# A change to a kernel

A Trainium2 kernel in Tile for eight cores. Each change is traced through the code before it is run; then its result is given, and at the end why.

## The inputs

From the reference program:

~~~python
kernel_name = 'mk_adaln_d1_jaxref_r4_47b42b'
~~~

The reference program's inputs, by name, type and shape, before any split over the cores:

~~~text
L0_attn_input_: bfloat16 [4, 512, 512]
L0_attn_in_proj_w: bfloat16 [3136, 512]
L0_attn_conv1d_weight: bfloat16 [2048, 1, 4]
L0_attn_conv1d_bias: bfloat16 [2048]
L0_attn_z_bias: bfloat16 [1024]
L0_attn_D: bfloat16 [64]
L0_attn_out_proj_w: bfloat16 [512, 1024]
L0_ffn_weight: bfloat16 [512, 512]
L0_ffn_bias: bfloat16 [512]
L0_c: bfloat16 [4, 512]
L0_wmod: bfloat16 [512, 3072]
~~~

## The kernel

This version passes the check below.

~~~python
import numpy as np
import ml_dtypes
import concourse.bass as bass
import concourse.tile as tile
from concourse import mybir
from concourse.libnrt import ArmIdentity
from concourse.kernels.custom_comms.operand import get_peer_info
F32 = mybir.dt.float32
BF = mybir.dt.bfloat16
AF = mybir.ActivationFunctionType
OP = mybir.AluOpType
ET = mybir.EngineType
NARMS = 128
BIG = 1.0e30
def input_shard_spec():
    ab = ("core_a", "core_b")
    return {
        "L0_attn_input_": (ab, None, None),
        "L0_c": (ab, None),
    }
I32 = mybir.dt.int32
def _consts():
    bf = ml_dtypes.bfloat16
    i = np.arange(128)
    same = (i[:, None] // 64) == (i[None, :] // 64)
    tri = ((i[:, None] <= i[None, :]) & same).astype(np.float32)
    striu = ((i[:, None] > i[None, :]) & same).astype(np.float32)
    ind = np.zeros((128, 2, 128), np.float32)
    ind[:64, 0, :] = 1.0
    ind[64:, 1, :] = 1.0
    f32c = np.concatenate([tri, striu, ind.reshape(128, 256)], axis=1)
    ohe = np.zeros((64, 4, 128), np.float32)
    for g in range(4):
        for m in range(128):
            ohe[(m // 16) * 4 + g, g, m] = -1.0
            ohe[32 + (m // 16) * 4 + g, g, m] = -1.0
    roh = np.zeros((16, 8, 64), np.float32)
    for r in range(16):
        roh[r, r % 8, :] = 1.0
    lc = np.zeros((68, 2, 64), np.float32)
    for k in range(64):
        lc[k, :, k + 1:] = 0.0
        for z in range(64):
            if z > k:
                lc[k, :, z] = -BIG
    for cp in range(2):
        for hl in range(2):
            lc[64 + cp * 2 + hl, cp, :] = -1.0
    roh = np.repeat(roh[:, :, None, :], 16, axis=2)
    return f32c.astype(bf), ohe.reshape(64, 512).astype(bf), roh.reshape(16, 8192).astype(bf), lc.reshape(68, 128).astype(bf)
def kernel(tc, ins, outs):
    nc = tc.nc
    x_d = ins["L0_attn_input_"]
    w_d = ins["L0_attn_in_proj_w"]
    cw_d = ins["L0_attn_conv1d_weight"]
    cb_d = ins["L0_attn_conv1d_bias"]
    zb_d = ins["L0_attn_z_bias"]
    D_d = ins["L0_attn_D"]
    wo_d = ins["L0_attn_out_proj_w"]
    wf_d = ins["L0_ffn_weight"]
    fb_d = ins["L0_ffn_bias"]
    c_d = ins["L0_c"]
    wm_d = ins["L0_wmod"]
    out_d = outs[0]
    f32c_np, ohe_np, roh_np, lc_np = _consts()
    f32c_d = nc.inline_tensor(f32c_np)
    ohe_d = nc.inline_tensor(ohe_np)
    roh_d = nc.inline_tensor(roh_np)
    lc_d = nc.inline_tensor(lc_np)
    scr = nc.dram_tensor("s_scr", (64, 512), BF)
    par_s = nc.sync.partition_id() % 2
    par_g = nc.gpsimd.partition_id() % 2
    par_p = nc.tensor.partition_id() % 2
    ds = bass.ds
    arms = [ArmIdentity(k, n=NARMS) for k in range(NARMS)]
    by_logical = {a.logical: a for a in arms}
    groups = [list(range(8))]
    def peer(arm, r):
        base = arm.logical - arm.logical % 8
        return get_peer_info(arm.pa, by_logical[base + r].pa)
    from contextlib import ExitStack
    with ExitStack() as es:
        sb = es.enter_context(tc.sbuf_pool(name="sb", bufs=1))
        wk = es.enter_context(tc.sbuf_pool(name="wk", bufs=2))
        ek = es.enter_context(tc.sbuf_pool(name="ek", bufs=5))
        el = es.enter_context(tc.sbuf_pool(name="el", bufs=8))
        ps = es.enter_context(tc.psum_pool(name="ps", bufs=8))
        rg = sb.tile([128, 2, 4, 128], BF, name="rg")
        fin = sb.tile([128, 8, 2, 512], BF, name="fin")
        cc = es.enter_context(tc.collective(replica_groups=groups, shared_outs=[rg[:], fin[:]], sems=5))
        es.enter_context(tc.manual_schedule(engines={ET.PE, ET.Activation, ET.DVE, ET.SP, ET.Pool}))
        def pf(name):
            return ps.tile([128, 512], F32, name=name, tag="b")
        def pb(name):
            return ps.tile([128, 1024], BF, name=name, tag="b")
        V, A, G = nc.vector, nc.scalar, nc.gpsimd
        x = sb.tile([128, 4, 512], BF, name="x", tag="m_x")
        x_v = x_d[0].rearrange("(t p) d -> p t d", p=128)
        cT = sb.tile([128, 4], BF, name="cT")
        A.dma_start(out=cT[:], in_=c_d[0].rearrange("(k p) -> p k", p=128))
        nc.sync.dma_start(out=x[:, 0:2], in_=x_v[:, 0:2])
        nc.sync.dma_start(out=x[:, 2:4], in_=x_v[:, 2:4])
        wn = sb.tile([128, 12, 512], BF, name="wn", tag="m_wn")
        wdt = sb.tile([32, 512], BF, name="wdt")
        def wload(dst, base, blocks, step):
            nc.sync.dma_start(
                out=dst,
                in_=w_d[ds(base + par_s * step, blocks * 128), :].rearrange("(b p) d -> p b d", p=128),
            )
        wm1 = sb.tile([128, 4, 1024], BF, name="wm1", tag="m_w1")
        wm_v = wm_d.rearrange("(k p) e -> p k e", p=128)
        nc.sync.dma_start(out=wm1[:, 0:2], in_=wm_v[:, 0:2, 0:1024])
        nc.sync.dma_start(out=wm1[:, 2:4], in_=wm_v[:, 2:4, 0:1024])
        wload(wn[:, 4:6, :], 1024, 2, 256)
        wload(wn[:, 6:8, :], 1536, 2, 256)
        nc.sync.dma_start(out=wdt[:], in_=w_d[ds(3072 + par_s * 32, 32), :])
        cw = sb.tile([128, 8, 4], BF, name="cw")
        cbt = sb.tile([128, 8], BF, name="cbt")
        zbt = sb.tile([128, 4], BF, name="zbt")
        regions = ((0, 4, 0, 512), (4, 2, 1024, 256), (6, 2, 1536, 256))
        for (o, n, base, step) in regions:
            nc.sync.dma_start(out=cbt[:, o:o + n],
                              in_=cb_d[ds(base + par_s * step, n * 128)].rearrange("(b p) -> p b", p=128))
        f32c = sb.tile([128, 512], BF, name="f32c")
        nc.sync.dma_start(out=f32c[:], in_=f32c_d[:, :])
        tri = f32c[:, 0:128]
        striu = f32c[:, 128:256]
        wload(wn[:, 0:4, :], 0, 4, 512)
        wload(wn[:, 8:12, :], 2048, 4, 512)
        R = sb.tile([84, 8, 16, 64], BF, name="R")
        L = sb.tile([84, 16, 128], BF, name="L")
        nc.sync.dma_start(out=R[68:84].rearrange("p h a s -> p (h a s)"), in_=roh_d[:, :])
        nc.sync.dma_start(out=L[0:68], in_=lc_d[:, :].unsqueeze(1).to_broadcast([68, 16, 128]))
        ohe_t = sb.tile([64, 4, 128], BF, name="ohe")
        nc.sync.dma_start(out=ohe_t[:].rearrange("p g m -> p (g m)"), in_=ohe_d[:, :])
        ident = sb.tile([128, 128], BF, name="ident")
        G.memset(ident[:], 1.0)
        G.affine_select(out=ident[:], in_=ident[:], pattern=[[-1, 128]], compare_op=OP.is_equal,
                        fill=0.0, base=0, channel_multiplier=1)
        eps = sb.tile([128, 1], F32, name="eps")
        dmy = sb.tile([128, 1], F32, name="dmy")
        G.memset(eps[:], 1e-5)
        for (o, n, base, step) in regions:
            G.dma_start(out=cw[:, o:o + n, :],
                        in_=cw_d[ds(base + par_g * step, n * 128), 0, :].rearrange("(b p) k -> p b k", p=128))
        raw = sb.tile([128, 8, 515], BF, name="raw", tag="m_raw")
        G.memset(raw[:, :, 0:3], 0.0)
        dg = sb.tile([128, 12, 128], BF, name="dg")
        DGI = {5: 0, 7: 1, 3: 2}
        VCONV = (4, 6, 0)
        SCONV = (1, 2)
        def rfill(a):
            G.tensor_copy(out=R[0:64, a:a + 4].rearrange("k h a s -> k (h a) s"),
                          in_=ident[0:64, 0:64].unsqueeze(1).to_broadcast([64, 64, 64]))
        rfill(0)
        cwf = sb.tile([128, 8, 4], F32, name="cwf")
        G.tensor_copy(out=cwf[:], in_=cw[:])
        cbf = sb.tile([128, 8], F32, name="cbf")
        G.tensor_copy(out=cbf[:], in_=cbt[:])
        rfill(4)
        G.dma_start(out=zbt[:], in_=zb_d[ds(par_g * 512, 512)].rearrange("(b p) -> p b", p=128))
        Db = sb.tile([128, 32], BF, name="Db")
        G.dma_start(out=Db[:], in_=D_d[ds(par_g * 32, 32)].partition_broadcast(128))
        fbt = sb.tile([128, 4], BF, name="fbt")
        G.dma_start(out=fbt[:], in_=fb_d[:].rearrange("(b p) -> p b", p=128))
        for o in (5, 7, 3):
            G.affine_select(
                out=dg[:, DGI[o] * 4:DGI[o] * 4 + 4, :],
                in_=cw[:, o:o + 1, :].rearrange("p b k -> p (b k)").unsqueeze(2).to_broadcast([128, 4, 128]),
                pattern=[[0, 4], [-1, 128]], compare_op=OP.is_equal, fill=0.0, base=0,
                channel_multiplier=1,
            )
        zbf = sb.tile([128, 4], F32, name="zbf")
        G.tensor_copy(out=zbf[:], in_=zbt[:])
        Xp = sb.tile([128, 4, 16, 64], BF, name="Xp")
        wmg = sb.tile([128, 4, 1024], BF, name="wmg", tag="m_g")
        won = sb.tile([128, 2, 4, 512], BF, name="won")
        wo_v = wo_d.rearrange("(b p) e -> p b e", p=128)
        wfn = sb.tile([128, 4, 512], BF, name="wfn")
        xm = sb.tile([128, 2, 512], BF, name="xm")
        def wg(i):
            nc.sync.dma_start(out=wmg[:, :, i * 512:(i + 1) * 512], in_=wm_v[:, :, 1024 + i * 1536:1536 + i * 1536])
        def late1():
            nc.sync.dma_start(out=wfn[:], in_=wf_d.rearrange("(b p) e -> p b e", p=128))
            nc.sync.dma_start(out=won[:, 0], in_=wo_v[:, :, ds(par_s * 512, 512)])
        def late2():
            nc.sync.dma_start(out=won[:, 1], in_=wo_v[:, :, ds((1 - par_s) * 512, 512)])
            for r in range(2):
                nc.sync.dma_start(out=xm[:, r, :], in_=x_d[0, ds(r * 256 + par_s * 128, 128), :])
        scT = sb.tile([128, 4], BF, name="scT")
        A.activation(out=scT[:], in_=cT[:], func=AF.Silu)
        def warm(n, w=128):
            junk = pf("junk")
            for _ in range(n):
                nc.tensor.matmul(junk[:, 0:w], lhsT=ident[:], rhs=ident[:, 0:w], start=True, stop=True)
        A.activation(out=dmy[:], in_=eps[:], func=AF.Sqrt)
        st1 = sb.tile([128, 4, 6], F32, name="st1")
        mv1 = sb.tile([128, 4, 2], F32, name="mv1")
        sd1 = sb.tile([128, 4], F32, name="sd1")
        rs1 = sb.tile([128, 4], F32, name="rs1")
        nm1 = sb.tile([128, 1], F32, name="nm1")
        xn = sb.tile([128, 4, 512], BF, name="xn", tag="m_xn")
        def xnorm(t):
            V.tensor_scalar(out=xn[:, t, :], in0=x[:, t, :], scalar1=mv1[:, t, 0:1], scalar2=rs1[:, t:t + 1],
                            op0=OP.subtract, op1=OP.mult)
        for tp in range(2):
            for t in (2 * tp, 2 * tp + 1):
                V.bn_stats(out=st1[:, t, :], in_=x[:, t, :])
            if tp == 1:
                V.reciprocal(out=rs1[:, 0:2], in_=sd1[:, 0:2])
            for t in (2 * tp, 2 * tp + 1):
                V.bn_aggr(out=mv1[:, t, :], in_=st1[:, t, :])
            A.activation(out=sd1[:, 2 * tp:2 * tp + 2], in_=mv1[:, 2 * tp:2 * tp + 2, 1], func=AF.Sqrt, bias=eps[:])
        V.scalar_tensor_tensor(out=nm1[:], in0=mv1[:, 1, 0:1], scalar=-1.0, in1=rs1[:, 1:2], op0=OP.mult, op1=OP.mult)
        xnorm(0)
        A.activation(out=xn[:, 1, :], in_=x[:, 1, :], func=AF.Identity, scale=rs1[:, 1:2], bias=nm1[:])
        V.reciprocal(out=rs1[:, 2:4], in_=sd1[:, 2:4])
        xnorm(2)
        xnorm(3)
        def evac(eng, out, in_):
            if eng is A:
                A.copy(out=out, in_=in_)
            else:
                V.tensor_copy(out=out, in_=in_)
        WT = sb.tile([128, 4, 1536], BF, name="WT")
        wtd = sb.tile([128, 4, 32], BF, name="wtd")
        def wtrans(bp, eng):
            tps = pb("wtps")
            v = tps[:].rearrange("p (b k q) -> p b k q", b=2, k=4)
            for b2 in range(2):
                for k in range(4):
                    nc.tensor.transpose(v[:, b2, k, :], wn[:, bp * 2 + b2, k * 128:(k + 1) * 128], ident[:])
            if eng is None:
                return v
            evac(eng, WT[:, :, bp * 256:(bp + 1) * 256].rearrange("p k (b q) -> p b k q", b=2), v)
        def wdt_trans():
            tpd = pb("wtps")
            vd = tpd[:, 0:128].rearrange("p (k q) -> p k q", k=4)
            for k in range(4):
                nc.tensor.transpose(vd[:, k, :], wdt[:, k * 128:(k + 1) * 128], ident[0:32, 0:32])
            A.copy(out=wtd[:], in_=vd)
        mps = pf("mps")
        def mods1(ks):
            for k in ks:
                for j in range(8):
                    nc.tensor.matmul(mps[:, j:j + 1], lhsT=wm1[:, k, j * 128:(j + 1) * 128], rhs=scT[:, k:k + 1],
                                     start=(k == 0 and j == 0), stop=(k == 3), skip_group_check=True)
        jk = pf("junk")
        nc.tensor.matmul(jk[0:64, 0:64], lhsT=ident[:, ds(par_p, 64)], rhs=ident[:, 0:64], start=True, stop=True)
        warm(104, 48)
        mods1((0, 1))
        warm(10)
        def hot(n):
            junk = pf("junk")
            for _ in range(n):
                nc.tensor.matmul(junk[:], lhsT=ident[:], rhs=WT[:, 0, 0:512], start=True, stop=True)
        hv = []
        def htrans(tp):
            tps = pb("hps")
            v = tps[:].rearrange("p (t k q) -> p t k q", t=2, k=4)
            hv.append(v)
            for t2 in range(2):
                for k in range(4):
                    nc.tensor.transpose(v[:, t2, k, :], xn[:, tp * 2 + t2, k * 128:(k + 1) * 128], ident[:])
        htrans(0)
        mods1((2, 3))
        htrans(1)
        mod1 = sb.tile([128, 8], F32, name="mod1")
        V.tensor_copy(out=mod1[:, 0:4], in_=mps[:, 0:4])
        V.tensor_scalar(out=mod1[:, 4:8], in0=mps[:, 4:8], scalar1=1.0, scalar2=None, op0=OP.add)
        hT = sb.tile([128, 4, 512], BF, name="hT", tag="m_h")
        for tp in range(2):
            for k in range(4):
                o = hT[:, k, tp * 256:(tp + 1) * 256].rearrange("p (t q) -> p t q", t=2)
                if tp == 1 and k < 3:
                    A.activation(out=o, in_=hv[tp][:, :, k, :], func=AF.Identity, scale=mod1[:, 4 + k:5 + k],
                                 bias=mod1[:, k:k + 1])
                else:
                    V.tensor_scalar(out=o, in0=hv[tp][:, :, k, :], scalar1=mod1[:, 4 + k:5 + k],
                                    scalar2=mod1[:, k:k + 1], op0=OP.mult, op1=OP.add)
        warm(6)
        wdt_trans()
        wtrans(2, V)
        wt3 = wtrans(3, None)
        dt = sb.tile([128, 4, 32], F32, name="dt")
        dtf = dt[:].rearrange("p t h -> p (t h)")
        def dtcalc():
            dps = pf("dps")
            dpv = dps[:, 0:128].rearrange("p (t h) -> p t h", t=4)
            for t in range(4):
                for k in range(4):
                    nc.tensor.matmul(dpv[:, t, :], lhsT=hT[:, k, t * 128:(t + 1) * 128], rhs=wtd[:, k, :],
                                     start=(k == 0), stop=(k == 3))
            A.activation(out=dtf, in_=dps[:, 0:128], func=AF.Softplus)
            A.activation(out=dmy[:], in_=eps[:], func=AF.Exp)
        vacc = {}
        cv = sb.tile([128, 8, 512], BF, name="cv")
        zs = sb.tile([128, 4, 512], BF, name="zs")
        bs = cv[:, 4:6, :]
        cs = cv[:, 6:8, :]
        pj = {}
        def proj(e):
            pj[e] = p1 = pf("p1")
            for k in range(4):
                nc.tensor.matmul(p1[:], lhsT=WT[:, k, e * 128:(e + 1) * 128], rhs=hT[:, k, :], start=(k == 0), stop=(k == 3))
        def take(e):
            p1 = pj[e]
            if e >= 8:
                A.activation(out=zs[:, e - 8, :], in_=p1[:], func=AF.Silu, bias=zbf[:, e - 8:e - 7])
            elif e in VCONV:
                acc = ek.tile([128, 512], F32, name="acc")
                A.activation(out=acc[:], in_=p1[:], func=AF.Identity, scale=cwf[:, e, 3:4], bias=cbf[:, e:e + 1])
                vacc[e] = acc
            else:
                A.copy(out=raw[:, e, 3:515], in_=p1[:])
        def vconv(e):
            if e in SCONV:
                acc = vacc[e] = ek.tile([128, 512], F32, name="acc")
                V.tensor_scalar(out=acc[:], in0=raw[:, e, 3:515], scalar1=cwf[:, e, 3:4], scalar2=cbf[:, e:e + 1],
                                op0=OP.mult, op1=OP.add)
                for k in (0, 1, 2):
                    V.scalar_tensor_tensor(out=acc[:], in0=raw[:, e, k:k + 512], scalar=cwf[:, e, k:k + 1],
                                           in1=acc[:], op0=OP.mult, op1=OP.add)
                return
            acc = vacc[e]
            for d in (1, 2, 3):
                V.scalar_tensor_tensor(out=acc[:, d:512], in0=pj[e][:, 0:512 - d], scalar=cwf[:, e, 3 - d:4 - d],
                                       in1=acc[:, d:512], op0=OP.mult, op1=OP.add)
        def conv(e):
            pj[e] = p2 = pf("p2")
            for k in range(4):
                nc.tensor.matmul(p2[:], lhsT=dg[:, DGI[e] * 4 + k, :], rhs=raw[:, e, k:k + 512], start=(k == 0), stop=(k == 3))
        def silu(e):
            if e in vacc:
                A.activation(out=cv[:, e, :], in_=vacc[e][:], func=AF.Silu)
            else:
                A.activation(out=cv[:, e, :], in_=pj[e][:], func=AF.Silu, bias=cbf[:, e:e + 1])
        dt2 = sb.tile([128, 2, 4, 2, 8, 4], BF, name="dt2")
        ST = sb.tile([64, 512], BF, name="ST")
        dec = sb.tile([128, 2, 4, 2, 8], F32, name="dec")
        decs = sb.tile([128, 4, 32], BF, name="decs")
        rdt = sb.tile([128, 4, 32], F32, name="rdt")
        def dup():
            dv = dt[:].rearrange("p t (g h) -> p t h g", g=4)
            for a in range(2):
                V.tensor_copy(out=dt2[:, 0, :, a], in_=dv)
            for a in range(2):
                V.tensor_tensor(out=dt2[:, 1, :, a], in0=dv, in1=dt2[:, 0, :, a], op=OP.subtract)
        def cums():
            sps = pf("sps")
            for t in range(4):
                for z in range(2):
                    nc.tensor.matmul(sps[0:64, t * 128:(t + 1) * 128],
                                     lhsT=dt2[:, z, t].rearrange("p a h g -> p (a h g)"), rhs=tri,
                                     start=(z == 0), stop=(z == 1))
            V.tensor_copy(out=ST[:], in_=sps[0:64, :])
            V.tensor_tensor(out=ST[32:64, :], in0=sps[32:64, :], in1=ST[32:64, :], op=OP.subtract)
            nc.sync.dma_start(out=scr[:, :], in_=ST[:])
            wg(0)
            nc.sync.dma_start(out=L[68:84].rearrange("p a z -> p (a z)"),
                              in_=scr[:, :].rearrange("(a g) t -> a (g t)", g=4))
            for cp in range(2):
                nc.sync.dma_start(
                    out=R[64 + cp * 2:66 + cp * 2].rearrange("o h a s -> o (h a) s"),
                    in_=bass.AP(tensor=scr, offset=cp * 64, ap=[[16384, 2], [128, 128], [1, 64]]))
            wg(1)
            late1()
        tps_ = []
        def totals():
            tp_ = pf("tot")
            tps_.append(tp_)
            dtr = [dt2[:, z, :, 0].rearrange("p t h g -> p t g h") for z in range(2)]
            tv = tp_[:, 0:256].rearrange("p (c n) -> p c n", c=2)
            for cp in range(2):
                for z in range(2):
                    nc.tensor.matmul(tv[:, cp, :], lhsT=f32c[:, 256 + cp * 128:384 + cp * 128], rhs=dtr[z],
                                     start=(z == 0), stop=(z == 1))
            for z in range(2):
                nc.tensor.matmul(tp_[:, 256:384], lhsT=striu, rhs=dtr[z], start=(z == 0), stop=(z == 1))
            for g2 in range(2):
                for cp in range(2):
                    src = tv[g2 * 64:(g2 + 1) * 64, cp, :].rearrange("p (t a b h) -> p t a b h", t=4, a=2, b=2)
                    A.activation(out=dec[g2 * 64:(g2 + 1) * 64, cp], in_=src[:, :, :, g2, :], func=AF.Exp, scale=-1.0)
            A.activation(out=decs[:].rearrange("p t h -> p (t h)"), in_=tp_[:, 256:384], func=AF.Exp, scale=-1.0)
        dx = sb.tile([128, 4, 512], BF, name="dx", tag="m_x")
        def dexp():
            G.memset(Xp[:].rearrange("p t h (b q) -> p (t h) b q", q=16)[:, :, 1:3, :], 0.0)
            G.tensor_copy(out=dx[:].rearrange("p t (h q) -> p (t h) q", q=16),
                          in_=decs[:].rearrange("p t h -> p (t h)").unsqueeze(2).to_broadcast([128, 128, 16]))
        def recip():
            V.reciprocal(out=rdt[:], in_=dt[:])
            V.tensor_tensor(out=rdt[:], in0=rdt[:], in1=Db[:].unsqueeze(1).to_broadcast([128, 4, 32]), op=OP.mult)
        E = sb.tile([128, 4, 512], BF, name="E", tag="m_xn")
        XX = sb.tile([128, 2, 4, 512], BF, name="XX", tag="m_g")
        Xs = XX[:, 0]
        Xd = XX[:, 1]
        Bt = sb.tile([128, 4, 256], BF, name="Bt")
        xps = {}
        def xbp(t):
            xp = xps[t] = pb("xp")
            for j in range(6):
                nc.tensor.transpose(xp[:, j * 128:(j + 1) * 128], cv[:, j, t * 128:(t + 1) * 128], ident[:])
            xq = xp[:, 0:512].rearrange("p (h a q) -> p h a q", a=2, q=16)
            pq = Xp[:, t].rearrange("p h (b q) -> p h b q", q=16)[:, :, 0:4:3, :]
            V.tensor_copy(out=pq, in_=xq)
            A.copy(out=Bt[:, t, :], in_=xp[:, 512:768])
        def xs(t):
            pq = Xp[:, t].rearrange("p h (b q) -> p h b q", q=16)[:, :, 0:4:3, :]
            V.tensor_tensor(out=Xs[:, t, :].rearrange("p (h a q) -> p h a q", a=2, q=16), in0=pq,
                            in1=dx[:, t, :].rearrange("p (h a q) -> p h a q", a=2, q=16), op=OP.mult)
        dr_ = sb.tile([128, 4, 512], BF, name="dr_")
        def rexp():
            G.tensor_copy(out=dr_[:].rearrange("p t (h q) -> p (t h) q", q=16),
                          in_=rdt[:].rearrange("p t h -> p (t h)").unsqueeze(2).to_broadcast([128, 128, 16]))
        def xd(t, eng=None):
            pq = Xp[:, t].rearrange("p h (b q) -> p h b q", q=16)
            (eng or V).tensor_tensor(out=Xd[:, t, :].rearrange("p (h a q) -> p h a q", a=2, q=16), in0=pq[:, :, 0:4:3, :],
                                     in1=dr_[:, t, :].rearrange("p (h a q) -> p h a q", a=2, q=16), op=OP.mult)
        Gs = sb.tile([128, 4, 4, 64], BF, name="Gs")
        def gmat():
            gp = [pf("gp") for _ in range(2)]
            for t in range(4):
                for cp in range(2):
                    tk = slice(t * 128 + cp * 64, t * 128 + cp * 64 + 64)
                    for a in range(2):
                        for g2 in range(2):
                            o = (t * 2 + a) * 64
                            nc.tensor.matmul(gp[g2][cp * 64:(cp + 1) * 64, o:o + 64],
                                             lhsT=bs[g2 * 64:(g2 + 1) * 64, a, tk], rhs=cs[g2 * 64:(g2 + 1) * 64, a, tk],
                                             start=True, stop=True)
            for g2 in range(2):
                A.copy(out=Gs[:].rearrange("p t (a b) s -> p t a b s", b=2)[:, :, :, g2, :],
                       in_=gp[g2][:].rearrange("p (t a s) -> p t a s", t=4, a=2))
        def expand():
            for g in range(4):
                ep = pf("ep")
                nc.tensor.matmul(ep[:], lhsT=ohe_t[:, g, :], rhs=ST[:], start=True, stop=True)
                A.activation(out=E[:, g, :], in_=ep[:], func=AF.Exp)
        mod2 = sb.tile([128, 8], F32, name="mod2")
        gfb = sb.tile([128, 4], BF, name="gfb")
        am = sb.tile([128, 4], F32, name="am")
        agb = sb.tile([128, 4], F32, name="agb")
        bw = wfn
        WoT = sb.tile([128, 8, 512], BF, name="WoT", tag="m_w1")
        bwT = sb.tile([128, 4, 512], BF, name="bwT", tag="m_h")
        gate = sb.tile([128, 8], F32, name="gate")
        sgn = sb.tile([128, 8], F32, name="sgn")
        dga = sb.tile([128, 4, 128], BF, name="dga")
        dgb = sb.tile([128, 4, 128], BF, name="dgb")
        def modsg():
            mg = pf("mg")
            for k in range(4):
                for j in range(8):
                    nc.tensor.matmul(mg[:, j:j + 1], lhsT=wmg[:, k, j * 128:(j + 1) * 128], rhs=scT[:, k:k + 1],
                                     start=(k == 0 and j == 0), stop=(k == 3), skip_group_check=True)
            V.tensor_copy(out=gate[:], in_=mg[:, 0:8])
            G.tensor_scalar(out=sgn[:], in0=gate[:], scalar1=0.0, scalar2=2.0, op0=OP.is_ge, op1=OP.mult)
            G.tensor_scalar(out=sgn[:], in0=sgn[:], scalar1=1.0, scalar2=None, op0=OP.subtract)
            G.tensor_tensor(out=gate[:], in0=gate[:], in1=sgn[:], op=OP.mult)
            G.tensor_scalar(out=gate[:], in0=gate[:], scalar1=0.25, scalar2=None, op0=OP.max)
            G.tensor_tensor(out=gate[:], in0=gate[:], in1=sgn[:], op=OP.mult)
            G.tensor_tensor(out=gfb[:], in0=gate[:, 4:8], in1=fbt[:], op=OP.mult)
        def gdiag():
            for b in range(4):
                G.tensor_scalar(out=dga[:, b, :], in0=ident[:], scalar1=gate[:, b:b + 1], scalar2=None, op0=OP.mult)
        wm_ = []
        def late3():
            wmb = sb.tile([128, 4, 1024], BF, name="wmb", tag="m_raw")
            nc.sync.dma_start(out=wmb[:], in_=wm_v[:, :, 1536:2560])
            wm_.append(wmb)
        def modsb():
            wmb = wm_[0]
            mb = pf("mb")
            for k in range(4):
                for j in range(8):
                    nc.tensor.matmul(mb[:, j:j + 1], lhsT=wmb[:, k, j * 128:(j + 1) * 128], rhs=scT[:, k:k + 1],
                                     start=(k == 0 and j == 0), stop=(k == 3), skip_group_check=True)
            wm_.append(mb)
        def modsb2():
            mb = wm_[1]
            V.tensor_copy(out=mod2[:, 0:4], in_=mb[:, 0:4])
            V.tensor_scalar(out=mod2[:, 4:8], in0=mb[:, 4:8], scalar1=1.0, scalar2=None, op0=OP.add)
        def absmean(b):
            V.tensor_reduce(out=am[:, b:b + 1], in_=wfn[:, b, :], axis=mybir.AxisListType.X, op=OP.add, apply_absolute_value=True)
        def bdiag():
            G.tensor_tensor(out=agb[:], in0=am[:], in1=gate[:, 4:8], op=OP.mult)
            G.tensor_scalar(out=agb[:], in0=agb[:], scalar1=1.0 / 256.0, scalar2=None, op0=OP.mult)
        def bdiag2():
            for b in range(4):
                V.tensor_scalar(out=dgb[:, b, :], in0=ident[:], scalar1=agb[:, b:b + 1], scalar2=None, op0=OP.mult)
        def bsign():
            V.tensor_scalar(out=bw[:], in0=wfn[:], scalar1=0.0, scalar2=0.5, op0=OP.is_ge, op1=OP.subtract)
        def wo_trans(j, eng):
            tps = pf("wtf")
            for b in range(4):
                nc.tensor.matmul(tps[:, b * 128:(b + 1) * 128], lhsT=won[:, j // 4, b, (j % 4) * 128:(j % 4 + 1) * 128],
                                 rhs=dga[:, b, :], start=True, stop=True)
            evac(eng, WoT[:, j, :], tps[:])
        def bw_trans(j, eng):
            tps = pf("wtf")
            for b in range(4):
                nc.tensor.matmul(tps[:, b * 128:(b + 1) * 128], lhsT=bw[:, b, j * 128:(j + 1) * 128],
                                 rhs=dgb[:, b, :], start=True, stop=True)
            evac(eng, bwT[:, j, :], tps[:])
        gts = [sb.tile([128, 2, 4, 128], BF, name=f"gt{r}") for r in range(2)]
        oc = fin[:, 0]
        S = [sb.tile([128, 2, 128], BF, name=f"S{c}") for c in range(8)]
        G.memset(S[0][:], 0.0)
        Ms = {}
        NV = 0
        eLs = {}
        def delta(t, after=None):
            for g in range(4):
                if after and g in after:
                    evac_s(after[g])
                dl = pf("dl")
                nc.tensor.matmul(dl[:], lhsT=L[:, g * 4 + t, :], rhs=R[:, :, g * 4 + t, :], start=True, stop=True)
                eL = eLs[t, g] = el.tile([128, 8, 64], BF, name="eL")
                A.activation(out=eL[:].rearrange("p h s -> p (h s)"), in_=dl[:], func=AF.Exp)
        def mmul(t, gs=(0, 1, 2, 3), eng=None):
            if t > 3:
                return
            if t not in Ms:
                Ms[t] = wk.tile([128, 4, 8, 64], BF, name="M")
            for g in gs:
                (eng or V).tensor_tensor(out=Ms[t][:, g], in0=eLs[t, g][:],
                                in1=Gs[:, t, g, :].unsqueeze(1).to_broadcast([128, 8, 64]), op=OP.mult)
        sps_ = {}
        def states(c):
            t, cp = c // 2, c % 2
            sp = pf("sp")
            spv = sps_[c] = sp[:, 0:256].rearrange("p (a q) -> p a q", a=2)
            for g in range(4):
                g2, a = g % 2, g // 2
                nc.tensor.matmul(spv[g2 * 64:(g2 + 1) * 64, a, :],
                                 lhsT=Bt[cp * 64:(cp + 1) * 64, t, g * 64:(g + 1) * 64],
                                 rhs=Xs[cp * 64:(cp + 1) * 64, t, g * 128:(g + 1) * 128],
                                 start=True, stop=True)
            if c == 0:
                A.copy(out=S[1][:], in_=spv)
            elif c < 5:
                evac_s(c)
        def evac_s(c):
            se = sb.tile([128, 2, 128], F32, name=f"se{c}")
            A.copy(out=se[:], in_=sps_[c])
            sps_[c] = se[:]
        def chain(c):
            if c == 0:
                return
            t, cp = c // 2, c % 2
            tm = wk.tile([128, 2, 128], F32, name="tm")
            eng = V if c < NV else G
            eng.tensor_tensor(
                out=tm[:].rearrange("p a (h q) -> p (a h) q", q=16),
                in0=S[c][:].rearrange("p a (h q) -> p (a h) q", q=16),
                in1=dec[:, cp, t].rearrange("p a h -> p (a h)").unsqueeze(2).to_broadcast([128, 16, 16]),
                op=OP.mult)
            eng.tensor_tensor(out=S[c + 1][:], in0=tm[:], in1=sps_[c], op=OP.add)
        yys = {}
        def yoff(t):
            yo = [pf("yo") for _ in range(2)]
            for cp in range(2):
                c = 2 * t + cp
                tk = slice(c * 64, c * 64 + 64)
                for g in range(4):
                    g2, a = g % 2, g // 2
                    o = (cp * 2 + a) * 64
                    nc.tensor.matmul(yo[g2][:, o:o + 64], lhsT=S[c][g2 * 64:(g2 + 1) * 64, a, :],
                                     rhs=cs[g2 * 64:(g2 + 1) * 64, a, tk], start=True, stop=True)
            yys[t] = [yo]
        def ydiag(t, fill=0):
            M = Ms[t]
            yd = [pf("yd") for _ in range(2)]
            for cp in range(2):
                for g in range(4):
                    nc.tensor.matmul(yd[cp][:, g * 64:(g + 1) * 64], lhsT=Xd[:, t, g * 128:(g + 1) * 128],
                                     rhs=ident[:, cp * 64:(cp + 1) * 64], start=(g == 0), stop=False, skip_group_check=True)
            for _ in range(fill):
                nc.tensor.matmul(yd[1][:, 256:512], lhsT=ident[:], rhs=WT[:, 0, 0:256], start=False, stop=True,
                                 skip_group_check=True)
            for g in range(4):
                for a in range(2):
                    for j in range(4):
                        h = g * 8 + j * 2 + a
                        for cp in range(2):
                            nc.tensor.matmul(
                                yd[cp][32 * j:32 * j + 32, g * 64:(g + 1) * 64],
                                lhsT=Xp[cp * 64:(cp + 1) * 64, t, h // 2, a * 32:a * 32 + 32],
                                rhs=M[cp * 64:(cp + 1) * 64, g, j * 2 + a, :],
                                start=False, stop=(g == 3 and a == 1), skip_group_check=True)
            yys[t].append(yd)
        t12 = {}
        def gate1(t):
            yo = yys[t][0]
            t1 = wk.tile([128, 4, 2, 64], F32, name="t1")
            t12[t] = t1
            for g2 in range(2):
                V.tensor_tensor(
                    out=t1[:].rearrange("p (a b) c s -> p a b c s", b=2)[:, :, g2],
                    in0=yo[g2][:, 0:256].rearrange("p (c a s) -> p a c s", c=2, a=2),
                    in1=E[:, g2::2, t * 128:(t + 1) * 128].rearrange("p a (c s) -> p a c s", c=2),
                    op=OP.mult)
        def gate2(t):
            yd = yys[t][1]
            t1 = t12[t]
            t2 = wk.tile([128, 4, 128], BF, name="t2")
            t12[t] = t2
            for cp in range(2):
                V.tensor_tensor(out=t2[:, :, cp * 64:(cp + 1) * 64], in0=t1[:, :, cp, :],
                                in1=yd[cp][:, 0:256].rearrange("p (g s) -> p g s", g=4), op=OP.add)
        def gate3(t):
            V.tensor_tensor(out=gts[t // 2][:, t % 2], in0=t12[t][:], in1=zs[:, :, t * 128:(t + 1) * 128], op=OP.mult)
        def exchange(r):
            for arm in tc.SwitchCoreId([ET.Pool], n=NARMS):
                me = arm.logical % 8
                p = peer(arm, me ^ 1)
                cc.remote_dma(rg[:, r], gts[r][:, 1 - me % 2], remote_sem=cc.sems[r],
                              pid=p.peer_pid, routing_id=p.peer_routing_id, dma_engine_mask=p.peer_dma_mask)
            cc.wait_inc(cc.sems[r], 16, acquire=[rg[:, r]])
        ops = {}
        HF = (slice(0, 256), slice(256, 512))
        def outproj(r, part):
            if part == 0:
                ops[r] = [pf("op") for _ in range(2)]
                for hf in range(2):
                    nc.tensor.matmul(ops[r][hf][:, 0:256], lhsT=ident[:], rhs=xm[:, r, HF[hf]], start=True, stop=False,
                                     skip_group_check=True)
                    for j in range(4):
                        nc.tensor.matmul(ops[r][hf][:, 0:256], lhsT=gts[r][:, ds(par_p, 1), j, :].rearrange("p a q -> p (a q)"),
                                         rhs=WoT[:, j, HF[hf]], start=False, stop=False, skip_group_check=True)
            else:
                for hf in range(2):
                    for j in range(4):
                        nc.tensor.matmul(ops[r][hf][:, 0:256], lhsT=rg[:, r, j, :], rhs=WoT[:, 4 + j, HF[hf]], start=False,
                                         stop=True, skip_group_check=True)
        tl = {}
        def presqrt():
            A.activation(out=dmy[:], in_=eps[:], func=AF.Sqrt)
        def stats(r):
            st = sb.tile([128, 2, 6], F32, name=f"st2{r}")
            mv = sb.tile([128, 2], F32, name=f"mv2{r}")
            ve = sb.tile([128, 1], F32, name=f"ve{r}")
            rs = sb.tile([128, 1], F32, name=f"rs{r}")
            nm = sb.tile([128, 1], F32, name=f"nm{r}")
            dr = sb.tile([128, 128], BF, name=f"dr{r}")
            xc = wk.tile([128, 512], BF, name="xc")
            for hf in range(2):
                V.bn_stats(out=st[:, hf, :], in_=ops[r][hf][:, 0:256])
            V.bn_aggr(out=mv[:], in_=st[:])
            A.activation(out=ve[:], in_=mv[:, 1:2], func=AF.Sqrt, bias=eps[:])
            V.tensor_scalar(out=nm[:], in0=mv[:, 0:1], scalar1=-1.0, scalar2=None, op0=OP.mult)
            V.tensor_scalar(out=xc[:, 0:256], in0=ops[r][0][:, 0:256], scalar1=mv[:, 0:1], scalar2=None, op0=OP.subtract)
            A.activation(out=xc[:, 256:512], in_=ops[r][1][:, 0:256], func=AF.Identity, bias=nm[:])
            V.reciprocal(out=rs[:], in_=ve[:])
            V.tensor_scalar(out=dr[:], in0=ident[:], scalar1=rs[:], scalar2=None, op0=OP.mult)
            tl[r] = (xc, dr)
        def normT(r):
            xc, dr = tl[r]
            h2 = wk.tile([128, 4, 128], BF, name="h2")
            for k in (0, 2, 1, 3):
                hp = ops[r][k // 2][:, 256 + (k % 2) * 128:384 + (k % 2) * 128]
                nc.tensor.matmul(hp, lhsT=xc[:, k * 128:(k + 1) * 128], rhs=dr[:], start=False, stop=True,
                                 skip_group_check=True)
            for k in (0, 2, 1, 3):
                hp = ops[r][k // 2][:, 256 + (k % 2) * 128:384 + (k % 2) * 128]
                if k < 2:
                    V.tensor_scalar(out=h2[:, k, :], in0=hp, scalar1=mod2[:, 4 + k:5 + k], scalar2=mod2[:, k:k + 1],
                                    op0=OP.mult, op1=OP.add)
                else:
                    A.activation(out=h2[:, k, :], in_=hp, func=AF.Identity, scale=mod2[:, 4 + k:5 + k],
                                 bias=mod2[:, k:k + 1])
            tl[r] = h2
        def ffn_const(r):
            for b in range(4):
                nc.tensor.matmul(ops[r][b // 2][:, (b % 2) * 128:(b % 2 + 1) * 128],
                                 lhsT=gfb[:, b:b + 1].to_broadcast([128, 128]), rhs=ident[:], start=False, stop=False,
                                 skip_group_check=True)
        def ffn(r):
            h2 = tl[r]
            for hf in range(2):
                c0 = hf * 256
                op = ops[r][hf]
                for k in (0, 2, 1, 3):
                    nc.tensor.matmul(op[:, 0:256], lhsT=h2[:, k, :], rhs=bwT[:, k, HF[hf]], start=False,
                                     stop=True, skip_group_check=True)
        def ffn_out(r, engs):
            for hf in range(2):
                evac(engs[hf], oc[:, r, HF[hf]], ops[r][hf][:, 0:256])
        out_v = out_d.rearrange("b (r q p) e -> r q p b e", r=2, q=2, p=128)
        def gather(r, parts):
            for arm in tc.SwitchCoreId([ET.Pool, ET.SP], n=NARMS):
                me = arm.logical % 8
                for (n, c0, c1) in parts:
                    if me == 0:
                        cc.wait_inc(cc.sems[n], 80, acquire=[fin[:, 1:8, r, c0:c1]])
                        for q in (1, 0):
                            nc.sync.dma_start(out=out_v[r, q, :, :, c0:c1], in_=fin[:, q::2, r, c0:c1])
                    else:
                        p = peer(arm, 0)
                        cc.remote_dma(fin[:, me, r, c0:c1], oc[:, r, c0:c1], remote_sem=cc.sems[n],
                                      pid=p.peer_pid, routing_id=p.peer_routing_id, dma_engine_mask=p.peer_dma_mask)
        dtcalc()
        dup()
        proj(4)
        take(4)
        cums()
        evac(A, WT[:, :, 768:1024].rearrange("p k (b q) -> p b k q", b=2), wt3)
        totals()
        proj(5)
        vconv(4)
        take(5)
        late2()
        wtrans(0, A)
        proj(6)
        take(6)
        vconv(6)
        wtrans(1, A)
        proj(7)
        take(7)
        proj(0)
        take(0)
        expand()
        vconv(0)
        proj(1)
        take(1)
        delta(0)
        recip()
        dexp()
        proj(2)
        take(2)
        vconv(1)
        proj(3)
        take(3)
        wtrans(4, V)
        rexp()
        modsg()
        gdiag()
        vconv(2)
        wtrans(5, V)
        absmean(0)
        conv(5)
        conv(3)
        conv(7)
        silu(4)
        silu(0)
        silu(5)
        silu(1)
        silu(3)
        silu(2)
        late3()
        proj(8)
        silu(6)
        silu(7)
        xbp(0)
        xbp(1)
        xd(0, G)
        proj(9)
        xs(0)
        states(0)
        states(1)
        chain(1)
        xs(1)
        absmean(1)
        absmean(2)
        gmat()
        states(2)
        states(3)
        chain(2)
        xd(1, G)
        chain(3)
        take(8)
        xbp(2)
        xbp(3)
        take(9)
        proj(10)
        xs(2)
        xs(3)
        take(10)
        proj(11)
        states(4)
        take(11)
        states(5)
        states(6)
        chain(4)
        xd(2, G)
        mmul(0)
        yoff(0)
        ydiag(0, 5)
        delta(1, {2: 5, 3: 6})
        gate1(0)
        absmean(3)
        gate2(0)
        bsign()
        gate3(0)
        chain(5)
        chain(6)
        yoff(1)
        delta(2)
        mmul(1)
        ydiag(1, 2)
        gate1(1)
        wo_trans(0, A)
        wo_trans(1, A)
        delta(3)
        gate2(1)
        gate3(1)
        exchange(0)
        mmul(2, (3,), G)
        mmul(2, (0, 1, 2))
        xd(3, G)
        mmul(3, (0,), G)
        bdiag()
        yoff(2)
        gate1(2)
        ydiag(2)
        wo_trans(2, A)
        wo_trans(3, A)
        yoff(3)
        mmul(3, (1,))
        gate2(2)
        gate3(2)
        mmul(3, (2, 3))
        wo_trans(4, A)
        wo_trans(5, A)
        gate1(3)
        wo_trans(6, A)
        wo_trans(7, A)
        ydiag(3)
        outproj(0, 0)
        presqrt()
        gate2(3)
        gate3(3)
        exchange(1)
        bdiag2()
        outproj(0, 1)
        bw_trans(0, A)
        stats(0)
        bw_trans(1, A)
        bw_trans(2, A)
        bw_trans(3, V)
        modsb()
        modsb2()
        ffn_const(0)
        normT(0)
        outproj(1, 0)
        ffn(0)
        ffn_out(0, (V, A))
        gather(0, ((2, 0, 512),))
        outproj(1, 1)
        stats(1)
        hot(4)
        ffn_const(1)
        normT(1)
        warm(6)
        ffn(1)
        ffn_out(1, (V, A))
        gather(1, ((3, 0, 256), (4, 256, 512)))
~~~

## The check

Each version is built for the chip and then run in the instruction-level simulator with its race detector on. The run must end, and the outputs must be finite and agree with the reference within bounds. A version can fail by a data race, a semaphore race, a deadlock, NaN or inf, wrong values, a read of memory that it has not written, or a refusal by the build. The simulator fills memory that was never written with NaN and refuses most reads of bytes that still belong to an earlier tile. Tile gives a tile its slot at its first write; tiles of one tag take their slots in the order in which the code first writes them, while other ready work may be reordered; a deadlock over slots is found when the kernel is built. The race detector takes semaphore waits and drains, with what follows from them, as order. Queue order serves between TensorE's matmuls and transposes, except in the row-tile case below; on another engine it does not order a compute instruction's write after an earlier compute instruction's read, whatever the distance. It also counts as data races, when nothing orders them, two engines on one PSUM bank and 32-partition quadrant, reads included; two matmuls from different row tiles of one tiling mode into one bank and quadrant; and two Pool instructions in which different Q7 cores both read or both write the same 16 partitions, the cores being counted from each operand's start partition. A wait on an engine's compute instruction covers its earlier compute instructions. Most reads of SBUF or PSUM bytes last written under another tensor's name are refused, padding included.

## Change 1, to the kernel above

~~~diff
--- before.py
+++ after.py
@@ -71,6 +71,8 @@
     par_s = nc.sync.partition_id() % 2
     par_g = nc.gpsimd.partition_id() % 2
     par_p = nc.tensor.partition_id() % 2
+    quad_s = nc.sync.partition_id() // 2
+    quad_v = nc.vector.partition_id() // 2
     ds = bass.ds
     arms = [ArmIdentity(k, n=NARMS) for k in range(NARMS)]
     by_logical = {a.logical: a for a in arms}
@@ -87,7 +89,8 @@
         ps = es.enter_context(tc.psum_pool(name="ps", bufs=8))
         rg = sb.tile([128, 2, 4, 128], BF, name="rg")
         fin = sb.tile([128, 8, 2, 512], BF, name="fin")
-        cc = es.enter_context(tc.collective(replica_groups=groups, shared_outs=[rg[:], fin[:]], sems=5))
+        WX = sb.tile([128, 4, 2, 4, 128], BF, name="WX")
+        cc = es.enter_context(tc.collective(replica_groups=groups, shared_outs=[rg[:], fin[:], WX[:]], sems=6))
         es.enter_context(tc.manual_schedule(engines={ET.PE, ET.Activation, ET.DVE, ET.SP, ET.Pool}))
         def pf(name):
             return ps.tile([128, 512], F32, name=name, tag="b")
@@ -100,7 +103,8 @@
         A.dma_start(out=cT[:], in_=c_d[0].rearrange("(k p) -> p k", p=128))
         nc.sync.dma_start(out=x[:, 0:2], in_=x_v[:, 0:2])
         nc.sync.dma_start(out=x[:, 2:4], in_=x_v[:, 2:4])
-        wn = sb.tile([128, 12, 512], BF, name="wn", tag="m_wn")
+        wn = sb.tile([128, 4, 512], BF, name="wn", tag="m_wn")
+        wq = sb.tile([128, 2, 512], BF, name="wq")
         wdt = sb.tile([32, 512], BF, name="wdt")
         def wload(dst, base, blocks, step):
             nc.sync.dma_start(
@@ -111,8 +115,10 @@
         wm_v = wm_d.rearrange("(k p) e -> p k e", p=128)
         nc.sync.dma_start(out=wm1[:, 0:2], in_=wm_v[:, 0:2, 0:1024])
         nc.sync.dma_start(out=wm1[:, 2:4], in_=wm_v[:, 2:4, 0:1024])
-        wload(wn[:, 4:6, :], 1024, 2, 256)
-        wload(wn[:, 6:8, :], 1536, 2, 256)
+        wload(wn[:, 0:2, :], 1024, 2, 256)
+        for z in range(2):
+            nc.sync.dma_start(out=wq[:, z, :], in_=w_d[ds(2048 * z + par_s * 512 + quad_s * 128, 128), :])
+        wload(wn[:, 2:4, :], 1536, 2, 256)
         nc.sync.dma_start(out=wdt[:], in_=w_d[ds(3072 + par_s * 32, 32), :])
         cw = sb.tile([128, 8, 4], BF, name="cw")
         cbt = sb.tile([128, 8], BF, name="cbt")
@@ -125,14 +131,17 @@
         nc.sync.dma_start(out=f32c[:], in_=f32c_d[:, :])
         tri = f32c[:, 0:128]
         striu = f32c[:, 128:256]
-        wload(wn[:, 0:4, :], 0, 4, 512)
-        wload(wn[:, 8:12, :], 2048, 4, 512)
         R = sb.tile([84, 8, 16, 64], BF, name="R")
         L = sb.tile([84, 16, 128], BF, name="L")
         nc.sync.dma_start(out=R[68:84].rearrange("p h a s -> p (h a s)"), in_=roh_d[:, :])
         nc.sync.dma_start(out=L[0:68], in_=lc_d[:, :].unsqueeze(1).to_broadcast([68, 16, 128]))
         ohe_t = sb.tile([64, 4, 128], BF, name="ohe")
         nc.sync.dma_start(out=ohe_t[:].rearrange("p g m -> p (g m)"), in_=ohe_d[:, :])
+        nc.sync.dma_start(out=zbt[:], in_=zb_d[ds(par_s * 512, 512)].rearrange("(b p) -> p b", p=128))
+        Db = sb.tile([128, 32], BF, name="Db")
+        nc.sync.dma_start(out=Db[:], in_=D_d[ds(par_s * 32, 32)].partition_broadcast(128))
+        fbt = sb.tile([128, 4], BF, name="fbt")
+        nc.sync.dma_start(out=fbt[:], in_=fb_d[:].rearrange("(b p) -> p b", p=128))
         ident = sb.tile([128, 128], BF, name="ident")
         G.memset(ident[:], 1.0)
         G.affine_select(out=ident[:], in_=ident[:], pattern=[[-1, 128]], compare_op=OP.is_equal,
@@ -157,12 +166,6 @@
         G.tensor_copy(out=cwf[:], in_=cw[:])
         cbf = sb.tile([128, 8], F32, name="cbf")
         G.tensor_copy(out=cbf[:], in_=cbt[:])
-        rfill(4)
-        G.dma_start(out=zbt[:], in_=zb_d[ds(par_g * 512, 512)].rearrange("(b p) -> p b", p=128))
-        Db = sb.tile([128, 32], BF, name="Db")
-        G.dma_start(out=Db[:], in_=D_d[ds(par_g * 32, 32)].partition_broadcast(128))
-        fbt = sb.tile([128, 4], BF, name="fbt")
-        G.dma_start(out=fbt[:], in_=fb_d[:].rearrange("(b p) -> p b", p=128))
         for o in (5, 7, 3):
             G.affine_select(
                 out=dg[:, DGI[o] * 4:DGI[o] * 4 + 4, :],
@@ -171,7 +174,6 @@
                 channel_multiplier=1,
             )
         zbf = sb.tile([128, 4], F32, name="zbf")
-        G.tensor_copy(out=zbf[:], in_=zbt[:])
         Xp = sb.tile([128, 4, 16, 64], BF, name="Xp")
         wmg = sb.tile([128, 4, 1024], BF, name="wmg", tag="m_g")
         won = sb.tile([128, 2, 4, 512], BF, name="won")
@@ -222,7 +224,7 @@
                 A.copy(out=out, in_=in_)
             else:
                 V.tensor_copy(out=out, in_=in_)
-        WT = sb.tile([128, 4, 1536], BF, name="WT")
+        WT = sb.tile([128, 4, 512], BF, name="WT")
         wtd = sb.tile([128, 4, 32], BF, name="wtd")
         def wtrans(bp, eng):
             tps = pb("wtps")
@@ -233,6 +235,25 @@
             if eng is None:
                 return v
             evac(eng, WT[:, :, bp * 256:(bp + 1) * 256].rearrange("p k (b q) -> p b k q", b=2), v)
+        def share_trans():
+            tps = pb("wtps")
+            v = tps[:].rearrange("p (z k q) -> p z k q", z=2, k=4)
+            for z in range(2):
+                for k in range(4):
+                    nc.tensor.transpose(v[:, z, k, :], wq[:, z, k * 128:(k + 1) * 128], ident[:])
+            return tps
+        def share_send(tps):
+            V.tensor_copy(out=WX[:, ds(quad_v, 1)].rearrange("p o z k q -> p (o z k q)"), in_=tps[:])
+            for arm in tc.SwitchCoreId([ET.Pool], n=NARMS):
+                me = arm.logical % 8
+                for d in (2, 4, 6):
+                    p = peer(arm, me ^ d)
+                    cc.remote_dma(WX[:, me // 2], WX[:, me // 2], remote_sem=cc.sems[5],
+                                  pid=p.peer_pid, routing_id=p.peer_routing_id, dma_engine_mask=p.peer_dma_mask)
+            rfill(4)
+            G.tensor_copy(out=zbf[:], in_=zbt[:])
+        def share_recv():
+            cc.wait_inc(cc.sems[5], 32, acquire=[WX[:]])
         def wdt_trans():
             tpd = pb("wtps")
             vd = tpd[:, 0:128].rearrange("p (k q) -> p k q", k=4)
@@ -279,9 +300,9 @@
                     V.tensor_scalar(out=o, in0=hv[tp][:, :, k, :], scalar1=mod1[:, 4 + k:5 + k],
                                     scalar2=mod1[:, k:k + 1], op0=OP.mult, op1=OP.add)
         warm(6)
+        wtrans(0, V)
         wdt_trans()
-        wtrans(2, V)
-        wt3 = wtrans(3, None)
+        shr = share_trans()
         dt = sb.tile([128, 4, 32], F32, name="dt")
         dtf = dt[:].rearrange("p t h -> p (t h)")
         def dtcalc():
@@ -302,7 +323,13 @@
         def proj(e):
             pj[e] = p1 = pf("p1")
             for k in range(4):
-                nc.tensor.matmul(p1[:], lhsT=WT[:, k, e * 128:(e + 1) * 128], rhs=hT[:, k, :], start=(k == 0), stop=(k == 3))
+                if e >= 8:
+                    w = WX[:, e - 8, 1, k, :]
+                elif e < 4:
+                    w = WX[:, e, 0, k, :]
+                else:
+                    w = WT[:, k, (e - 4) * 128:(e - 3) * 128]
+                nc.tensor.matmul(p1[:], lhsT=w, rhs=hT[:, k, :], start=(k == 0), stop=(k == 3))
         def take(e):
             p1 = pj[e]
             if e >= 8:
@@ -700,23 +727,24 @@
                         cc.remote_dma(fin[:, me, r, c0:c1], oc[:, r, c0:c1], remote_sem=cc.sems[n],
                                       pid=p.peer_pid, routing_id=p.peer_routing_id, dma_engine_mask=p.peer_dma_mask)
         dtcalc()
+        share_send(shr)
         dup()
         proj(4)
         take(4)
         cums()
-        evac(A, WT[:, :, 768:1024].rearrange("p k (b q) -> p b k q", b=2), wt3)
+        wt3 = wtrans(1, None)
+        evac(A, WT[:, :, 256:512].rearrange("p k (b q) -> p b k q", b=2), wt3)
         totals()
         proj(5)
         vconv(4)
         take(5)
         late2()
-        wtrans(0, A)
         proj(6)
         take(6)
         vconv(6)
-        wtrans(1, A)
         proj(7)
         take(7)
+        share_recv()
         proj(0)
         take(0)
         expand()
@@ -731,12 +759,10 @@
         vconv(1)
         proj(3)
         take(3)
-        wtrans(4, V)
         rexp()
         modsg()
         gdiag()
         vconv(2)
-        wtrans(5, V)
         absmean(0)
         conv(5)
         conv(3)
~~~

### Trace

1. Hunks in order.
   - `quad_s` and `quad_v`: `partition_id() // 2` on SP and on DVE.
   - `WX` [128,4,2,4,128] BF is added, it joins `shared_outs`, and `sems` goes from 5 to 6.
   - `wn` shrinks to 4 blocks. `wq` [128,2,512] is new and loaded by SP.
   - The e=0..3 and 8..11 loads of `wn` are removed.
   - The loads of `zbt`, `Db` and `fbt` move from Pool to SP. `rfill(4)` and the `zbf` copy move into `share_send`.
   - `WT` goes from 1536 to 512 columns.
   - `share_trans`, `share_send` and `share_recv` are new: one PSUM tile of tag "b", three remote DMAs, `cc.sems[5]` with a wait for 32.
   - `proj` picks among `WX` and `WT`. Four `wtrans` calls are gone, and two are renumbered.

2. Space. `wn` loses 8·1024 = 8192 bytes per partition and `WT` loses 8192. `WX` adds 4·2·4·128·2 = 8192 and `wq` adds 2048. The net is −6144 bytes, so space closes.

3. Which rows land where? The old code loaded e=0..3 from `0 + par*512 + e*128` and e=8..11 from `2048 + par*512 + (e-8)*128`. The new DMA reads `2048 * z + par_s * 512 + quad_s * 128`, so core 0 takes row 0 and row 2048, core 5 (par 1, quad 2) takes 768 and 2816, and core 7 takes 896 and 2944. The last row read is 3071. Peers `me ^ 2`, `me ^ 4` and `me ^ 6` keep the parity of `me`, so all four owners of one parity half exchange among themselves. Core 5 sends to 7, 1 and 3.

4. Layout. The transpose gives `v[p, z, k, q] = wq[q, z, k*128+p]`. The copy puts it flat into `WX[:, quad]` as (z,k,q): 1024 elements on both sides, and 2 KiB is one PSUM bank. `proj(0)` reads `WX[:, 0, 0, k, :]` and `proj(11)` reads `WX[:, 3, 1, k, :]`. These are the weights formerly at `WT[:, k, e*128:...]`, so values agree.

5. `WT` renumbering. `wn[:, 0:2]` holds base 1024 (e=4,5) and `wn[:, 2:4]` holds base 1536 (e=6,7). `wtrans(0, V)` fills columns 0:256 before `proj(4)`, which reads 0:128; `proj(5)` reads 128:256. `wtrans(1, None)` with `evac(A, WT[:, :, 256:512]...)` comes before `proj(6)` and `proj(7)`, whose last columns are 384:512. `hot` reads `WT[:, 0, 0:512]` and `ydiag` reads 0:256; both are in bounds and fully written by then.

6. Does the wait for 32 match the increments? Three senders at 16 would give 48. The passing gather waits for 80 with seven senders, not 112, so the mask reduces some transfers. The exchange with `me ^ 1` counts 16. That leaves 64 for cores 2..7 sending to core 0. If the two cores of an SEngine count alike, then 2, 4 and 6 give 32. The senders to core 0 in the new code are exactly those. For the other receivers the same total follows if the masks depend on relative position; 16 for the same die and 8 for each of the two cross-die peers is one split that fits. The mask code is not printed, but 32 agrees with 80 − 16 halved. `sems[5]` has no other waiter, and six semaphores were requested.

7. Is the send ordered after the copy into `WX`? DVE writes `WX[:, ds(quad_v, 1)]` at a register offset, and Pool sends `WX[:, me // 2]`. Tracing sees a dynamic slice and a static one of the same tile. A tracker of accesses must assume overlap over the dynamic range, so Pool waits on the DVE copy. At run time `quad_v` equals `me // 2`, provided partition ids are 0..7.

8. Could an incoming remote write collide with that copy? Core 5 writes its own slot 2. The arriving writes fill slot 3 from core 7, slot 0 from core 1 and slot 1 from core 3. They are disjoint bytes. Source and destination of a remote DMA have equal indices, but on different cores. Afterwards nothing rewrites `WX`, so the outgoing reads have no later local writer.

9. Reads by TensorE. `share_recv` runs on Pool with `acquire=[WX[:]]`, before `proj(0)`. The matmuls therefore wait on the Pool wait, which follows the three sends, which follow the DVE copy. The own slot and the received slots are both covered, and all bytes were written under the name `WX`.

10. Deadlock over Pool? Each core sends before it waits. The data sent depends only on local work: the `wq` DMA, eight transposes and the DVE copy. Pool then does `rfill(4)`, the `zbf` copy and the wait. Work before `proj(0)` needs only earlier Pool results (`cwf`, `cbf`, `ident` and `eps` among them). `delta(0)` needs `rfill(4)`, which comes before the wait. No cycle between cores appears.

11. PSUM slots. Around the change the order is wtps, wtps, wtps (`shr`), dps, p1, sps, wtps, tot, p1. `shr` is freed by DVE before `dup`; formerly `wt3` was held until after `cums`. The new `wt3` is freed by ACT straight after `take(4)`, and p1(4) is freed by `vconv(4)`, which needs no later matmul. Eight slots suffice, and the four removed `wtrans` calls only lower pressure.

12. Moved loads. `zbt` is allocated before its SP DMA, and `par_s` is the SP register. `Db` and `fbt` are defined before `recip` and `modsg`. All are BF to BF, so no cast is asked of HWDGE. `rfill(4)` writes `R[0:64]`, apart from the DMA rows 64..83. Its Pool operands all start at partition 0, so the Q7 cores line up.

13. Legality. The DVE copy reads PSUM and writes SBUF; transposes write BF into a BF PSUM tile; `WX` as lhsT is SBUF with a unit step. Whether `// 2` carries a bound that keeps `ds(quad_v, 1)` within 4 is the builder's matter; the Trainium skill does not say, and nothing printed shows a refusal.

14. Forecast. No fault follows from the printed lines. The riskiest new access is the TensorE read of received `WX` slots, closed by `cc.wait_inc(cc.sems[5], 32, acquire=[WX[:]])` before `proj(0)`. The remaining doubts are an unequal increment count on some core, which would hang if it fell short of 32, and the bounds of the register quotient. A pass is expected.

Verdict before the run: it passes the check (chance of passing: 77 in 100).

### Result

The version passed the check.

## Why change 1 passed

A near version deadlocked:

~~~text
concourse.bass_interp.DeadlockException: Deadlock detected!
 Core 0 deadlocked waiting for Sem127 (PE_88), sem=243 is_ge 247 in instruction I-962
 Core 0 deadlocked waiting for Sem112 (Activation_88), sem=21 is_ge 22 in instruction I-975
 Core 6 dea
~~~

From that version to this one:

~~~diff
--- before.py
+++ after.py
@@ -254,5 +254,5 @@
             G.tensor_copy(out=zbf[:], in_=zbt[:])
         def share_recv():
-            cc.wait_inc(cc.sems[5], 48, acquire=[WX[:]])
+            cc.wait_inc(cc.sems[5], 32, acquire=[WX[:]])
         def wdt_trans():
             tpd = pb("wtps")
~~~

The riskiest place is the count declared for the three incoming pushes. `for d in (2, 4, 6):` gives each core three senders, but a send through `dma_engine_mask=p.peer_dma_mask` need not add 16. The passing code shows this: core 0's gather declares 80 for seven senders, and the exchange with `me ^ 1` declares 16. That leaves 64 for six cores, and half of it, 32, for the three of one parity, if the two cores of each pair count alike. A split of 16 from the same die and 8 from each of the other two fits both 80 and 32; the mask code is not printed.

The rule, from settled tool behaviour: `wait_inc` called as here executes nothing itself, but later accesses of the `acquire` buffers wait for the declared count. With `cc.wait_inc(cc.sems[5], 32, acquire=[WX[:]])`, the matmuls of `proj(0)` on `WX` start once all pushes have landed.

The near version differs only in 48, a count that never arrives. Its message shows I-962 waiting for PE_88 at 243 of 247, and I-975 for Activation_88 at 21 of 22. Likely the four missing PE counts are `proj(0)`'s four matmuls, with ACT's `take(0)` and then `vconv(0)` stuck behind them. The message does not name the pair.

On a chip. No chip run of this version is shown, and a pass in the simulator leaves that open.

The trace in hindsight. The forecast was right. Step 6 decided it: 80 − 16 = 64, halved to 32, which recounts correctly, although the split by die was a guess about unprinted mask code.

Step 9 is false in "`share_recv` runs on Pool" and "The matmuls therefore wait on the Pool wait": the call runs nothing on Pool. The `WX` reads themselves wait for the count, and the tile dependency on the DVE copy covers the own slot.

Step 10 is false in "Pool then does `rfill(4)`, the `zbf` copy and the wait": Pool holds no wait there, so no Pool cycle could arise from it.

The pass settles step 6's count, step 7's dynamic slice against the static one, and step 13's bound on the `// 2` quotient, as far as build and simulator go.

To carry over. When a change adds remote DMAs that use a peer's engine mask, derive the declared count from counts that already work for the same peers, here 80 and 16, and do not assume 16 per sender.
